# A change to a kernel

A Trainium2 kernel in Tile. Each change is traced through the code before it is run; then its result is given, and at the end why.

## The inputs

From the reference program:

~~~python
kernel_name = 'mk_gnn_resnorm_d1_gnn_r8_36cd62'
_drawn_inputs = setup_inputs
def setup_inputs(seed: int=0):
    np.random.seed(seed)
    _w = jnp.asarray
    def _rec_inputs():
        import jax
        import jax.numpy as jnp
        _gk = jax.random.key(seed)
        x = -0.000202 + 1 * jax.random.normal(jax.random.fold_in(_gk, 1), (12500, 128), jnp.float32)
        _s = jax.random.randint(jax.random.fold_in(_gk, 2), (100000,), 0, 12500, jnp.int32)
        _d = jax.random.randint(jax.random.fold_in(_gk, 3), (100000,), 0, 12500, jnp.int32)
        _loop = jnp.arange(12500, dtype=jnp.int32)
        src = jnp.concatenate([_s, _d, _loop])
        dst = jnp.concatenate([_d, _s, _loop])
        _o = jnp.argsort(dst, stable=True)
        src = src[_o]
        dst = dst[_o]
        edge_attr_128 = -4.21973e-05 + 0.999841 * jax.random.normal(jax.random.fold_in(_gk, 11), (212500, 128), jnp.float32)
        return (x, src, dst, edge_attr_128)
    x, src, dst, edge_attr_128 = _rec_inputs()
    def _L0_gnn_setup():
        import jax, jax.numpy as jnp
        import numpy as np
        NUM_HEADS = 8
        BN_EPS = 1e-05
        ATTN_EPS = 1e-06
        key = jax.random.key(seed)
        N, E, D = (6250, 75000, 128)
        ks = jax.random.split(key, 7)
        s = 1.0 / np.sqrt(D).astype(np.float32)
        return {'x': jax.random.normal(ks[0], (N, D), jnp.float32), 'edge_attr': jax.random.normal(ks[1], (E, D), jnp.float32), 'WQ': jax.random.normal(ks[2], (D, D), jnp.float32) * s, 'WK': jax.random.normal(ks[3], (D, D), jnp.float32) * s, 'WV': jax.random.normal(ks[4], (D, D), jnp.float32) * s, 'WE': jax.random.normal(ks[5], (D, D), jnp.float32) * s, 'bn_gamma': jnp.ones((D,), jnp.float32), 'bn_beta': jnp.zeros((D,), jnp.float32), 'edge_index': jax.random.randint(ks[6], (2, E), 0, N, dtype=jnp.int32)}
    _L0_gnn_all = _L0_gnn_setup()
    _L0_gnn_in = {k: v for k, v in _L0_gnn_all.items() if k in ('WQ', 'WK', 'WV', 'WE', 'bn_gamma', 'bn_beta')}
    del _L0_gnn_all
    return {'x': x, 'src': src, 'dst': dst, 'edge_attr_128': edge_attr_128, 'L0_gnn_WQ': _L0_gnn_in['WQ'], 'L0_gnn_WK': _L0_gnn_in['WK'], 'L0_gnn_WV': _L0_gnn_in['WV'], 'L0_gnn_WE': _L0_gnn_in['WE'], 'L0_gnn_bn_gamma': _L0_gnn_in['bn_gamma'], 'L0_gnn_bn_beta': _L0_gnn_in['bn_beta']}
def setup_inputs(seed=0):
    import zlib
    import numpy as np
    out = dict(_drawn_inputs(seed))
    spreads = {'L0_gnn_bn_gamma': (1.0, 0.2), 'L0_gnn_bn_beta': (0.0, 0.1)}
    factors = {}
    for name, (base, spread) in spreads.items():
        noise = np.random.default_rng([zlib.crc32(name.encode()), seed]).standard_normal(out[name].shape)
        drawn = base * np.exp(spread * noise) if base else spread * noise
        out[name] = jnp.asarray(drawn.astype(out[name].dtype))
    for name, factor in factors.items():
        out[name] = (out[name] * factor).astype(out[name].dtype)
    return out
~~~

## The kernel

This version passes the check below.

~~~python
from contextlib import ExitStack
import concourse.bass as bass
import concourse.tile as tile
from concourse import mybir
from concourse.bass import ds
from concourse._compat import with_exitstack
F32 = mybir.dt.float32
BF16 = mybir.dt.bfloat16
I32 = mybir.dt.int32
AF = mybir.ActivationFunctionType
OP = mybir.AluOpType
AX = mybir.AxisListType
ET = mybir.EngineType
P = 128
H = 8
DH = 16
W = P + H
G = 8
CH = 512
NSLOT = 9
NX = 8
EARLY = 4
RUN = 27
ROWS = 8
FIRST_ROW = 5
ROW_LAG = 3
LAST = [5]
def plan(N, T):
    last = list(LAST)
    n, r = divmod(T - sum(last), G)
    assert n > 1
    if r == 1:
        last[0] += 1
    sizes = [G] * n + [r] * (r > 1) + last
    starts = [sum(sizes[:g]) for g in range(len(sizes))]
    cuts = list(range(0, N - 64, CH)) + [N - 64, N]
    due = {}
    thr = [0.0] * len(sizes)
    for j, c in enumerate(cuts[1:]):
        need = (c + (64 if c < N - CH else 24)) * T
        g = next((g for g, t in enumerate(starts) if t * N >= need), None)
        if g is not None:
            due.setdefault(g, []).append(j)
            thr[g] = float(c)
    return sizes, starts, cuts, due, thr
def row_groups(sizes):
    span = P // ROWS + ROW_LAG
    return list(range(max(FIRST_ROW + span, NX), sizes.count(G), P // ROWS))
@with_exitstack
def gnn_kernel(
    ctx: ExitStack,
    tc: tile.TileContext,
    x: bass.AP,
    xT: bass.AP,
    src: bass.AP,
    rsrc: bass.AP,
    dst: bass.AP,
    dstb: bass.AP,
    eaT: bass.AP,
    wq: bass.AP,
    wk: bass.AP,
    wv: bass.AP,
    we: bass.AP,
    gamma: bass.AP,
    beta: bass.AP,
    thr: bass.AP,
    out: bass.AP,
    slow_only: bool = False,
):
    nc = tc.nc
    N, D = out.shape
    T = src.shape[1]
    NG = dstb.shape[1]
    sizes, starts, cuts, due, _ = plan(N, T)
    NCH = len(cuts) - 1
    assert D == P and NG == len(sizes)
    ctx.enter_context(tc.manual_schedule())
    consts = ctx.enter_context(tc.tile_pool(name="consts", bufs=1))
    dram = ctx.enter_context(tc.tile_pool(name="dram", bufs=1, space=bass.MemoryType.DRAM))
    rows = ctx.enter_context(tc.tile_pool(name="rows", bufs=1))
    lps = ExitStack()
    wp = lps.enter_context(tc.tile_pool(name="work", bufs=2))
    psp = lps.enter_context(tc.tile_pool(name="psum", bufs=1, space=bass.MemoryType.PSUM))
    kvd = dram.tile([N, 2 * P], F32, name="kvd")
    nxg = min(NX, sum(k == G for k in sizes))
    srcs = consts.tile([P, T], I32, name="srcs")
    nc.scalar.dma_start(srcs[:, :nxg * G], src[:, :nxg * G])
    w_kv = consts.tile([P, 2 * P], F32, name="w_kv")
    nc.sync.dma_start(w_kv[:, :P], wk)
    nc.sync.dma_start(w_kv[:, P:], wv)
    hx = consts.tile([P, N + P], F32, name="hx")
    cut = min(RUN * G, sizes.count(G) * G)
    loaded = [0]
    def load_xT(upto):
        while loaded[0] < min(upto, N):
            c = loaded[0]
            n = min(512 if c < 1024 else 1024, N - c)
            nc.sync.dma_start(hx[:, c:c + n], xT[:, c:c + n])
            loaded[0] += n
    load_xT(1024)
    base_i = consts.tile([P, NG], I32, name="base_i")
    rel_i = consts.tile([P, T], I32, name="rel_i")
    rel = rel_i.bitcast(F32)
    w_q = consts.tile([P, P], F32, name="w_q")
    w_e = consts.tile([P, P], F32, name="w_e")
    gb = consts.tile([P, 2], F32, name="gb")
    def load_rest():
        nc.scalar.dma_start(base_i, bass.AP(tensor=dstb.tensor, offset=dstb.offset, ap=[[0, P], [1, NG]]))
        nc.scalar.dma_start(rel_i[:, :cut], dst[:, :cut])
        nc.scalar.dma_start(row_ids, rsrc)
        nc.scalar.dma_start(w_q, wq)
        nc.scalar.dma_start(w_e, we)
        nc.scalar.dma_start(srcs[:, nxg * G:cut], src[:, nxg * G:cut])
    def load_last():
        nc.scalar.dma_start(rel_i[:, cut:], dst[:, cut:])
        nc.scalar.dma_start(srcs[:, cut:], src[:, cut:])
        nc.scalar.dma_start(gb[:, 0:1], gamma)
        nc.scalar.dma_start(gb[:, 1:2], beta)
    io_i = wp.tile([P, 4, P], I32, name="xt", bufs=2)[:, 0, :]
    nc.gpsimd.iota(io_i, pattern=[[1, P]], base=0, channel_multiplier=0)
    pi_i = consts.tile([P, 1], I32, name="pi_i")
    nc.gpsimd.iota(pi_i, pattern=[[0, 1]], base=0, channel_multiplier=1)
    iota = consts.tile([P, P], F32, name="iota")
    nc.vector.tensor_copy(iota, io_i)
    piota = consts.tile([P, 1], F32, name="piota")
    nc.vector.tensor_copy(piota, pi_i)
    ident = consts.tile([P, P], F32, name="ident")
    nc.vector.tensor_scalar(ident, iota, piota, None, op0=OP.is_equal)
    ident_b = consts.tile([P, P], BF16, name="ident_b")
    nc.vector.tensor_copy(ident_b, ident)
    cent = consts.tile([P, P], F32, name="cent")
    nc.vector.tensor_scalar(cent, ident, -1.0 / P, None, op0=OP.add)
    ones = consts.tile([P, 1], F32, name="ones")
    nc.vector.memset(ones, 1.0)
    eps = consts.tile([P, 1], F32, name="eps")
    nc.vector.memset(eps, 1e-5)
    nc.vector.memset(hx[:, N:], 0.0)
    stats = consts.tile([P, NCH, 6], F32, name="stats")
    KV, XG, SLOT, PAIR = {}, {}, {}, {}
    free = list(range(NSLOT))
    pending = list(range(nxg, NG))
    table = [False]
    def slot(i):
        return rows.tile([P, 2 * G * P], F32, name=f"slot{i}")
    def kv_view(g, t):
        SLOT[g] = t[0]
        v = t[1].rearrange("p (g d) -> p g d", d=2 * P)
        KV[g] = lambda a, b, c, n=P: (v[:, a:b, c:c + n] if g not in by_row or b < G else
                                      by_row[g][:, :, c:c + n])
    def gather(out, table, e):
        nc.gpsimd.indirect_dma_start(out=out, out_offset=None, in_=table,
                                     in_offset=bass.IndirectOffsetOnAxis(ap=srcs[:, e:e + 1], axis=0))
    by_row = {g: None for g in row_groups(sizes)}
    fill = {}
    for k, g in enumerate(by_row):
        for i in range(P // ROWS):
            fill[g - ROW_LAG - P // ROWS + i] = (g, k, i)
    row_ids = consts.tile([P // ROWS, len(by_row) * ROWS], I32, name="row_ids")
    def parts(g, a, b):
        return [(a, b - 1), (b - 1, b)] if g in by_row and b == G else [(a, b)]
    def fetch_rows(g, k, i):
        if i == 0:
            by_row[g] = rows.tile([P, 1, 2 * P], F32, name="byrow", bufs=2)
        _, ids = nc.values_load_multi_w_load_instructions(
            row_ids[i:i + 1, k * ROWS:(k + 1) * ROWS], engines=(ET.SP,), min_val=0, max_val=N - 1,
            skip_runtime_bounds_check_because="node ids")
        for p, r in enumerate(ids, i * ROWS):
            nc.sync.dma_start(by_row[g][p:p + 1, 0, :], kvd[ds(r, 1), :])
    def load_kv():
        while free and pending and table[0]:
            g = pending.pop(0)
            i = free.pop(0)
            kv_view(g, (i, slot(i)))
            for j in range(sizes[g] - (g in by_row)):
                gather(KV[g](j, j + 1, 0, 2 * P).rearrange("p a d -> p (a d)"), kvd, starts[g] + j)
    for g in range(nxg):
        if g % 2 == 0:
            PAIR[g // 2] = free.pop(0)
            t = slot(PAIR[g // 2])
        XG[g] = t[:, (g % 2) * G * P:(g % 2 + 1) * G * P].rearrange("p (g d) -> p g d", d=P)
        for j in range(G):
            gather(XG[g][:, j, :], x, g * G + j)
    turn = [0]
    def evac(o, i, act=None):
        turn[0] += 1
        if act or (act is None and turn[0] % 2):
            nc.scalar.activation(o, i, AF.Copy)
        else:
            nc.vector.tensor_copy(o, i)
    def wide():
        t = psp.tile([P, 4, P], F32, name=("ps_e", "ps_q")[turn[0] % 2], bufs=2)
        return t.rearrange("p (a b) d -> p a (b d)", b=2)
    def turned():
        return psp.tile([P, 4, P], F32, name="ps_t", bufs=2)
    XT = {}
    def turn_x(g, a, act=None):
        XT[g, a] = wp.tile([P, 4, P], F32, name="xt", bufs=2)
        ps = turned()
        for j in range(4):
            nc.tensor.transpose(ps[:, j, :], XG[g][:, a + j, :], ident)
        evac(XT[g, a], ps, act)
    def project(g, a, ps_kv, act=None):
        for c in (0, 2):
            ps = ps_kv()
            for j in (0, 1):
                nc.tensor.matmul(ps[:, j, :], XT[g, a][:, c + j, :], w_kv, start=True, stop=True)
            evac(KV[g](a + c, a + c + 2, 0, 2 * P), ps, act)
        if a and (g % 2 or g == nxg - 1):
            free.append(PAIR[g // 2])
            load_kv()
    def within(f, g):
        if 0 <= g < NG:
            f(g)
    runs = []
    for g, k in enumerate(sizes):
        if runs and runs[-1][2] == k and runs[-1][1] - runs[-1][0] < RUN:
            runs[-1][1] = g + 1
        else:
            runs.append([g, g + 1, k])
    def vw(a, r):
        return a[:, starts[r[0]]:starts[r[0]] + (r[1] - r[0]) * r[2]].rearrange("p (g k) -> p g k", k=r[2])
    def bc(a, r):
        return a[:, r[0]:r[1], None].to_broadcast([P, r[1] - r[0], r[2]])
    base_f = consts.tile([P, NG], F32, name="base_f")
    lim = consts.tile([P, NG], F32, name="lim")
    keep = consts.tile([P, NG], F32, name="keep")
    carry = consts.tile([P, NG], F32, name="carry")
    def locate():
        nc.vector.tensor_copy(base_f, base_i)
        nc.vector.tensor_sub(lim[:, :NG - 1], base_f[:, 1:], base_f[:, :NG - 1])
        nc.vector.memset(lim[:, NG - 1:], float(P))
        nc.vector.tensor_scalar(keep, lim, piota, None, op0=OP.is_gt)
        nc.vector.tensor_scalar(carry, lim, piota, None, op0=OP.is_equal)
        nc.vector.tensor_scalar(lim, lim, float(P - 1), None, op0=OP.min)
    def place(r):
        nc.vector.tensor_copy(vw(rel, r), vw(rel_i, r))
        nc.vector.tensor_tensor(vw(rel, r), vw(rel, r), bc(base_f, r), op=OP.subtract)
    mv = consts.tile([P, 2], F32, name="mv")
    ab = consts.tile([P, 2], F32, name="ab")
    def norm_factors():
        nc.vector.bn_aggr(mv, stats)
        nc.scalar.activation(ab[:, 0:1], mv[:, 1:2], AF.Sqrt, bias=eps)
        nc.vector.reciprocal(ab[:, 0:1], ab[:, 0:1])
        nc.vector.tensor_mul(ab[:, 0:1], ab[:, 0:1], gb[:, 0:1])
        nc.vector.tensor_mul(ab[:, 1:2], ab[:, 0:1], mv[:, 0:1])
        nc.vector.tensor_sub(ab[:, 1:2], gb[:, 1:2], ab[:, 1:2])
    def shift_tiles():
        t = rows.tile([P, 4, 2 * P], F32, name="t", bufs=4)
        shift3, rows3 = t[:, 0, :65], t[:65, 1, :P // 2].bitcast(BF16)
        nc.vector.memset(rows3, 0.0)
        nc.vector.memset(shift3, 0.0)
        for r in (0, 32, 64):
            nc.vector.memset(rows3[r:r + 1, :], 1.0)
        return rows3, shift3
    warm = consts.tile([P, 1], F32, name="warm")
    bad = consts.tile([P, len(runs) + 1], F32, name="bad")
    bad_i = consts.tile([1, 1], I32, name="bad_i")
    def check(i):
        if i < len(runs):
            tmp = wp.tile([P, 4, P], F32, name="xt", bufs=2).rearrange("p a b -> p (a b)")[:, :RUN * G] \
                .rearrange("p (g k) -> p g k", k=G)
            r = runs[i]
            v = tmp[:, :r[1] - r[0], :r[2]]
            nc.vector.tensor_tensor(v, vw(rel, r), bc(lim, r), op=OP.is_gt)
            nc.vector.scalar_tensor_tensor(v, vw(rel, r), 0.0, v, op0=OP.is_lt, op1=OP.add,
                                           accum_out=bad[:, i:i + 1])
        elif i == len(runs):
            t, thr_s = (wp.tile([P, 4, P], F32, name="xt", bufs=2).rearrange("p a b -> p (a b)")[0:1, :NG]
                        for _ in range(2))
            assert NG <= 4 * P
            nc.sync.dma_start(thr_s, thr)
            nc.vector.memset(bad[:, i:], 0.0)
            nc.vector.tensor_tensor(t, base_f[0:1, :], thr_s, op=OP.is_lt)
            nc.vector.tensor_reduce(bad[0:1, i:], t, axis=AX.X, op=OP.add)
        elif i == len(runs) + 1:
            t = wp.tile([P, 1], F32, name="bad1", bufs=1)
            nc.vector.tensor_reduce(t, bad, axis=AX.X, op=OP.add)
            if slow_only:
                nc.vector.memset(t, 1.0)
            ps = psp.tile([P, P], F32, name="ps_m", bufs=1)
            nc.tensor.matmul(ps[0:1, 0:1], t, ones, start=True, stop=True)
            nc.vector.tensor_copy(bad_i, ps[0:1, 0:1])
    B4 = 4 * P
    NY = -(-N // B4)
    XR = {}
    todo = list(range(NY))
    def width(i):
        return min(B4, N - i * B4)
    def load_x():
        t = slot(free.pop(0))
        for k in range(4):
            if todo:
                i = todo.pop(0)
                XR[i] = t[:, k * B4:(k + 1) * B4]
                nc.sync.dma_start(XR[i][:, :width(i)], xT[:, i * B4:i * B4 + width(i)])
    EA, OH, OT, Q3, XW, BASE, MSG, QE, EH, OS, AT, AGG, OB = ({} for _ in range(13))
    def nt(g):
        return sizes[g]
    def halves(g):
        n = nt(g)
        return [(0, min(4, n))] + ([(4, n)] if n > 4 else [])
    def load(g):
        n = nt(g)
        EA[g] = wp.tile([P, G, P], F32, name="ea", bufs=3)
        nc.sync.dma_start(EA[g][:, :n, :].rearrange("p a b -> p (a b)"),
                          eaT[:, starts[g] * P:(starts[g] + n) * P])
    def project_main(g):
        half = [rows.tile([P, 4, 2 * P], F32, name="t", bufs=4) for _ in range(2)]
        KV[g] = lambda a, b, c, n=P: half[a // 4][:, a % 4:a % 4 + b - a, c:c + n]
        turn_x(g, 0, True)
        turn_x(g, 4, True)
        yield
        for a in (0, 4):
            project(g, a, lambda: turned().rearrange("p (a b) d -> p a (b d)", b=2), True)
            yield
    def q_window(g):
        b = nc.values_load(base_i[0:1, g:g + 1], engines=(ET.Activation,), min_val=0, max_val=N,
                           skip_runtime_bounds_check_because="a node id")
        BASE[g] = b
        XW[g] = wp.tile([P, P], F32, name="xw", bufs=4)
        nc.scalar.activation(XW[g], hx[:, ds(b, P)], AF.Copy)
    def onehot(g):
        n = nt(g)
        OB[g] = wp.tile([P, G, P], BF16, name="ob", bufs=2)
        nc.vector.tensor_tensor(OB[g][:, :n, :], iota[:, None, :].to_broadcast([P, n, P]),
                                rel[:, starts[g]:starts[g] + n, None].to_broadcast([P, n, P]), op=OP.is_equal)
    def transposes(g):
        n = nt(g)
        OT[g] = wp.tile([P, G, P], BF16, name="ot", bufs=2)
        ps = psp.tile([P, G, P], BF16, name="ps_t", bufs=2)
        for j in range(n):
            nc.tensor.transpose(ps[:, j, :], OB[g][:, j, :], ident_b)
        nc.scalar.activation(OT[g][:, :n, :], ps[:, :n, :], AF.Copy)
    def widen(g):
        n = nt(g)
        OH[g] = wp.tile([P, G, P], F32, name="oh", bufs=2)
        nc.scalar.activation(OH[g][:, :n, :], OB[g][:, :n, :], AF.Copy)
    PQ, QR = {}, {}
    def q_mm(g):
        PQ[g] = psp.tile([P, P], F32, name="ps_m", bufs=1)
        nc.tensor.matmul(PQ[g], XW[g], w_q, start=True, stop=True)
    def q_hi(g):
        Q3[g] = wp.tile([P, 3, P], BF16, name="q3", bufs=2)
        nc.scalar.activation(Q3[g][:, 0, :], PQ[g], AF.Copy, scale=0.25)
    def q_mid(g):
        QR[g] = wp.tile([P, P], F32, name="qr", bufs=1)
        nc.vector.scalar_tensor_tensor(QR[g], PQ[g], 0.25, Q3[g][:, 0, :], op0=OP.mult, op1=OP.subtract)
        nc.scalar.activation(Q3[g][:, 1, :], QR[g], AF.Copy)
    def q_lo(g):
        nc.vector.tensor_sub(Q3[g][:, 2, :], QR[g], Q3[g][:, 1, :])
    def ehqe(g):
        steps = project_main(g) if g < nxg and g not in SLOT else iter(())
        next(steps, None)
        if g:
            within(q_mm, g + 1)
            within(q_hi, g + 1)
        QE[g], EH[g] = [], []
        for i, (a, b) in enumerate(halves(g)):
            if i:
                yield
            next(steps, None)
            eh = psp.tile([P, 4, P], F32, name="ps_e", bufs=2)
            qe = psp.tile([P, 4, P], F32, name="ps_q", bufs=2)
            for j in range(a, b):
                for k in range(3):
                    nc.tensor.matmul(qe[:, j - a, :], OT[g][:, j, :], Q3[g][:, k, :],
                                     start=(k == 0), stop=(k == 2))
            for j in range(a, b):
                nc.tensor.matmul(eh[:, j - a, :], EA[g][:, j, :], w_e, start=True, stop=True)
            QE[g].append(qe)
            EH[g].append(eh)
    PR, SS, RZ = {}, {}, {}
    def products(g):
        PR[g] = wp.tile([P, G, P], F32, name="p", bufs=1)
        for i, (a, b) in enumerate(halves(g)):
            for c, d in parts(g, a, b):
                nc.vector.tensor_tensor(PR[g][:, c:d, :], KV[g](c, d, 0), QE[g][i][:, c - a:d - a, :], op=OP.mult)
        for i, (a, b) in enumerate(halves(g)):
            nc.vector.tensor_tensor(PR[g][:, a:b, :], PR[g][:, a:b, :], EH[g][i][:, :b - a, :], op=OP.mult)
    def scores(g):
        n = nt(g)
        SS[g] = wp.tile([P, G, H], F32, name="s", bufs=1)
        nc.vector.tensor_reduce(SS[g][:, :n, :], PR[g][:, :n, :].rearrange("p t (h d) -> p t h d", d=DH),
                                axis=AX.X, op=OP.add)
    def clip_exp(g):
        n = nt(g)
        nc.vector.tensor_scalar(SS[g][:, :n, :], SS[g][:, :n, :], 5.0, -5.0, op0=OP.min, op1=OP.max)
        MSG[g] = wp.tile([P, G, W], F32, name="msg", bufs=1)
        nc.scalar.activation(MSG[g][:, :n, P:], SS[g][:, :n, :], AF.Exp)
        if g == NG - 1:
            nc.scalar.activation(warm, eps, AF.Sqrt)
    def message(g):
        for a, b in (halves(g) if g < nxg and g not in SLOT else parts(g, 0, sizes[g])):
            nc.vector.tensor_tensor(
                MSG[g][:, a:b, :P].rearrange("p t (h d) -> p t h d", d=DH),
                KV[g](a, b, P).rearrange("p t (h d) -> p t h d", d=DH),
                MSG[g][:, a:b, P:, None].to_broadcast([P, b - a, H, DH]), op=OP.mult)
        if g in SLOT:
            free.append(SLOT[g])
            load_kv()
    def gather_sum(g):
        n = nt(g)
        AGG[g] = psp.tile([P, W], F32, name="ps_a", bufs=1)
        for j in range(n):
            if g and j == n - 1:
                nc.tensor.matmul(AGG[g][0:1, :], carry[:, g - 1:g], OS[g - 1], start=False, stop=False)
            nc.tensor.matmul(AGG[g], OH[g][:, j, :], MSG[g][:, j, :], start=(j == 0), stop=(j == n - 1))
    def sums_out(g):
        OS[g] = wp.tile([P, W], F32, name="os", bufs=2)
        nc.scalar.activation(OS[g], AGG[g], AF.Copy)
    def denom(g):
        RZ[g] = wp.tile([P, H], F32, name="rz", bufs=2)
        nc.vector.tensor_scalar(RZ[g], OS[g][:, P:], 1e-6, None, op0=OP.add)
    def recip(g):
        nc.vector.reciprocal(RZ[g], RZ[g])
    def attn(g):
        AT[g] = wp.tile([P, P], F32, name="at", bufs=1)
        nc.vector.scalar_tensor_tensor(
            AT[g].rearrange("p (h d) -> p h d", d=DH), OS[g][:, :P].rearrange("p (h d) -> p h d", d=DH),
            keep[:, g:g + 1], RZ[g][:, :, None].to_broadcast([P, H, DH]), op0=OP.mult, op1=OP.mult)
    def add_x(g):
        ps = psp.tile([P, P], F32, name="ps_m", bufs=1)
        nc.tensor.matmul(ps, AT[g], ident, start=True, stop=False)
        nc.tensor.matmul(ps, ident, XW[g], start=False, stop=True)
        nc.scalar.activation(hx[:, ds(BASE[g], P)], ps, AF.Copy)
    def bn_part(j):
        nc.vector.bn_stats(stats[:, j, :], hx[:, cuts[j]:cuts[j + 1]])
    NB = -(-N // P)
    def table_rows(b):
        t = rows.tile([P, 4, 2 * P], F32, name="t", bufs=4)
        for q in range(b, min(b + 4, NB), 2):
            ps = wide()
            m = min(2, NB - q)
            for i in range(m):
                n = min(P, N - (q + i) * P)
                nc.tensor.matmul(ps[:n, i, :], hx[:, (q + i) * P:(q + i) * P + n], w_kv, start=True, stop=True)
            fl = min(m, N // P - q)
            if fl:
                evac(t[:, q - b:q - b + fl, :], ps[:, :fl, :])
            if fl < m:
                nc.vector.tensor_copy(t[:n, q - b + fl, :], ps[:n, fl, :])
        full = min(4, N // P - b)
        if full > 0:
            nc.sync.dma_start(kvd[b * P:(b + full) * P, :].rearrange("(c p) d -> p c d", p=P), t[:, :full, :])
        if b + 4 > N // P and N % P:
            r0 = N // P * P
            nc.sync.dma_start(kvd[r0:N, :], t[:N - r0, N // P - b, :])
    NQ = -(-NB // 4)
    early = min(EARLY, nxg)
    piece = {}
    for k in range(2 * early):
        piece.setdefault(3 + k * (NQ - 4) // (2 * early), []).append((k // 2, 4 * (k % 2)))
    steps = [[(locate,)], [(place, runs[0])], [(onehot, 0), (q_window, 0)], [(transposes, 0), (q_mm, 0), (q_hi, 0)],
             [(q_mid, 0)], [(q_lo, 0), (q_window, 1), (onehot, 1)], [(transposes, 1), (q_mm, 1), (q_hi, 1)],
             [(q_mid, 1)], [(q_lo, 1)]]
    first_step = min(NQ // 3, NQ - len(steps))
    for q in range(NQ):
        load_xT((q + 5) * 4 * P)
        if q == 2:
            load_rest()
        for g, a in piece.get(q, []):
            if a == 0:
                i = free.pop(0)
                kv_view(g, (i, slot(i)))
            turn_x(g, a)
        table_rows(4 * q)
        for g, a in piece.get(q, []):
            project(g, a, wide)
        if q == NQ - 4:
            within(load, 0)
        k = q - first_step
        if 0 <= k < len(steps):
            for f, *a in steps[k]:
                f(*a)
    within(q_window, 2)
    table[0] = True
    load_kv()
    within(load, 1)
    within(load, 2)
    widen(0)
    for _ in ehqe(0):
        pass
    done = set()
    first_check, every = NG // 8, max(1, NG // (2 * len(runs) + 4))
    assert first_check + every * (len(runs) + 1) < NG
    for g in range(NG + 1):
        within(load, g + 3)
        if g in fill:
            fetch_rows(*fill[g])
        within(sums_out, g - 1)
        halves_left = ehqe(g + 1) if g + 1 < NG else iter(())
        next(halves_left, None)
        within(products, g)
        within(scores, g)
        within(denom, g - 1)
        within(clip_exp, g)
        for _ in halves_left:
            pass
        within(recip, g - 1)
        within(q_mid, g + 2)
        within(attn, g - 1)
        within(widen, g + 1)
        within(onehot, g + 2)
        within(transposes, g + 2)
        within(q_lo, g + 2)
        within(message, g)
        if g == 2:
            load_last()
        for r in runs[1:]:
            if g == max(0, r[0] - 10):
                place(r)
        if g >= first_check and (g - first_check) % every == 0:
            check((g - first_check) // every)
        while free and todo and not pending:
            load_x()
        within(add_x, g - 1)
        within(q_window, g + 3)
        within(gather_sum, g)
        if g == NG // 2:
            three = shift_tiles()
        if g == NG - 2:
            flag = [nc.values_load(bad_i[0:1, 0:1], min_val=0, max_val=1 << 20,
                                   skip_runtime_bounds_check_because="a count")]
        for j in due.get(g, []):
            bn_part(j)
            done.add(j)
    for j in range(NCH):
        if j not in done:
            bn_part(j)
    norm_factors()
    lps.close()
    with tc.If(flag[0] != 0):
        any_order(tc, N, T, hx, xT, src, dst, eaT, w_q, w_e, kvd, dram, ident, stats, cuts)
        norm_factors()
    fin = ctx.enter_context(tc.tile_pool(name="fin", bufs=3))
    fps = ctx.enter_context(tc.tile_pool(name="fps", bufs=8, space=bass.MemoryType.PSUM))
    Y, PY, V = {}, {}, {}
    pairs = [[i] for i in range(min(2, NY))] + [list(range(i, min(i + 2, NY))) for i in range(2, NY - 1, 2)]
    if pairs[-1][-1] < NY - 1:
        pairs.append([NY - 1])
    if len(pairs[-1]) > 1 and width(NY - 1) < B4:
        pairs[-1:] = [[NY - 2], [NY - 1]]
    def blocks(i):
        n = width(i)
        return [(k, min(P, n - k * P)) for k in range(-(-n // P))]
    rows3, shift3 = three
    nc.vector.tensor_copy(shift3[:, 0:65:32], ab[:, 1:2].to_broadcast([P, 3]))
    row_ps = fps.tile([P, 4, P], F32, name="ps_y", bufs=8)[:65, 0, :]
    nc.tensor.matmul(row_ps, shift3, cent, start=True, stop=True)
    row = fin.tile([65, P], BF16, name="row", bufs=1)
    rest = fin.tile([65, P], F32, name="rest", bufs=1)
    def shift_row():
        nc.vector.tensor_copy(row, row_ps)
        nc.vector.tensor_sub(rest, row_ps, row)
        nc.vector.tensor_copy(row[32:33], rest[32:33])
        nc.vector.tensor_copy(row[64:65], rest[64:65])
        nc.vector.tensor_sub(row[64:65], rest[64:65], row[64:65])
    def residual(i):
        c, n = i * B4, width(i)
        Y[i] = fin.tile([P, B4], F32, name="y", bufs=6)
        y, h = Y[i][:, :n], hx[:, c:c + n]
        if i in on_vector:
            nc.vector.scalar_tensor_tensor(y, h, ab[:, 0:1], XR[i][:, :n], op0=OP.mult, op1=OP.add)
        else:
            eng = nc.gpsimd if i else nc.vector
            eng.tensor_scalar(y, h, ab[:, 0:1], ab[:, 1:2], op0=OP.mult, op1=OP.add)
            eng.tensor_tensor(y, y, XR[i][:, :n], op=OP.add)
        if i == 0:
            shift_row()
    def centred(i):
        PY[i] = fps.tile([P, 4, P], F32, name="ps_y", bufs=8)
        whole = i in on_vector
        if whole:
            nc.tensor.matmul(PY[i], rows3, row[:, None, :].to_broadcast([65, 4, P]), start=True, stop=False)
        for k, m in blocks(i):
            nc.tensor.matmul(PY[i][:m, k, :], Y[i][:, k * P:k * P + m], cent, start=not whole,
                             stop=(k == 3 or not whole))
    def variance(p):
        v = fin.tile([P, 2, 4, 2], F32, name="v", bufs=4)
        V[p[0]] = v
        sq = fin.tile([P, P], F32, name="sq")
        if blocks(p[-1])[-1][1] < P:
            nc.vector.memset(v, 1.0)
        for h, i in enumerate(p):
            if i in by_stats:
                bn = fin.tile([P, 4, 6], F32, name="bn", bufs=2)
                for k in range(4):
                    nc.vector.bn_stats(bn[:, k, :], PY[i][:, k, :])
                for k in range(4):
                    nc.vector.bn_aggr(v[:, h, k, :], bn[:, k, :])
            else:
                for k, m in blocks(i):
                    nc.scalar.activation(sq[:m], PY[i][:m, k, :], AF.Square, scale=P ** -0.5,
                                         accum_out=v[:m, h, k, 1:2])
        nc.scalar.activation(spread(p), spread(p), AF.Sqrt, bias=eps)
    def spread(p):
        nb = len(blocks(p[-1]))
        return V[p[0]][:, :len(p), :nb, 1]
    def scaled(p):
        v = V[p[0]]
        nc.vector.reciprocal(spread(p), spread(p))
        o = fin.tile([P, 2, 4, P], F32, name="o")
        for h, i in enumerate(p):
            bl = blocks(i)
            c, fb = i * B4, sum(m == P for _, m in bl)
            if fb:
                nc.vector.tensor_tensor(o[:, h, :fb, :], PY[i][:, :fb, :],
                                        v[:, h, :fb, 1:2].to_broadcast([P, fb, P]), op=OP.mult)
                nc.sync.dma_start(out[c:c + fb * P, :].rearrange("(c p) d -> p c d", p=P), o[:, h, :fb, :])
            for k, m in bl[fb:]:
                nc.vector.tensor_scalar(o[:m, h, k, :], PY[i][:m, k, :], v[:m, h, k, 1:2], None, op0=OP.mult)
                nc.sync.dma_start(out[c + k * P:c + k * P + m, :], o[:m, h, k, :])
    on_vector = {i for i in range(2, NY, 2) if width(i) == B4}
    by_stats = {i for i in range(5, NY, 8) if width(i) == B4}
    for i in range(len(pairs) + 4):
        for f, k in ((residual, i), (centred, i - 1), (variance, i - 1), (scaled, i - 2)):
            if 0 <= k < len(pairs):
                if f in (residual, centred):
                    for c in pairs[k]:
                        f(c)
                else:
                    f(pairs[k])
def any_order(tc, N, T, hx, xT, src, dst, eaT, w_q, w_e, kvd, dram, ident, stats, cuts):
    nc = tc.nc
    NB = -(-N // P)
    qd = dram.tile([NB * P + P, P], F32, name="qd")
    acc = dram.tile([NB * P + P, W], F32, name="acc")
    with tc.tile_pool(name="ao", bufs=1) as ap, \
            tc.tile_pool(name="ao_ps", bufs=1, space=bass.MemoryType.PSUM) as pp:
        nc.sync.dma_start(hx[:, :N], xT)
        zero = ap.tile([P, W], F32, name="zero")
        nc.vector.memset(zero, 0.0)
        for b in range(NB + 1):
            nc.sync.dma_start(acc[b * P:(b + 1) * P, :], zero)
            qs = ap.tile([P, P], F32, name="qs", bufs=2)
            if b < NB:
                n = min(P, N + P - b * P)
                ps = pp.tile([P, P], F32, name="ps_q", bufs=2)
                nc.tensor.matmul(ps[:n], hx[:, b * P:b * P + n], w_q, start=True, stop=True)
                nc.vector.tensor_copy(qs[:n], ps[:n])
            else:
                nc.vector.memset(qs, 0.0)
            nc.sync.dma_start(qd[b * P:(b + 1) * P, :], qs)
        si = ap.tile([P, 1], I32, name="si")
        di = ap.tile([P, 1], I32, name="di")
        df = ap.tile([P, 1], F32, name="df")
        ea = ap.tile([P, P], F32, name="ea1")
        kv = ap.tile([P, 2 * P], F32, name="kv1")
        qe = ap.tile([P, P], F32, name="qe1")
        ac = ap.tile([P, W], F32, name="ac1")
        sel = ap.tile([P, P], F32, name="sel")
        s = ap.tile([P, H], F32, name="s1")
        msg = ap.tile([P, W], F32, name="msg1")
        with tc.For_i(0, T) as t:
            nc.sync.dma_start(si, src[:, ds(t, 1)])
            nc.sync.dma_start(di, dst[:, ds(t, 1)])
            nc.sync.dma_start(ea, eaT[:, ds(t * P, P)])
            nc.gpsimd.indirect_dma_start(out=kv, out_offset=None, in_=kvd,
                                         in_offset=bass.IndirectOffsetOnAxis(ap=si[:, :1], axis=0))
            nc.gpsimd.indirect_dma_start(out=qe, out_offset=None, in_=qd,
                                         in_offset=bass.IndirectOffsetOnAxis(ap=di[:, :1], axis=0))
            nc.gpsimd.indirect_dma_start(out=ac, out_offset=None, in_=acc,
                                         in_offset=bass.IndirectOffsetOnAxis(ap=di[:, :1], axis=0))
            nc.vector.tensor_copy(df, di)
            dt = pp.tile([P, P], F32, name="ps_d")
            nc.tensor.transpose(dt, df.to_broadcast([P, P]), ident)
            nc.vector.tensor_scalar(sel, dt, df, None, op0=OP.is_equal)
            eh = pp.tile([P, P], F32, name="ps_e1")
            nc.tensor.matmul(eh, ea, w_e, start=True, stop=True)
            nc.vector.scalar_tensor_tensor(qe, qe, 0.25, kv[:, :P], op0=OP.mult, op1=OP.mult)
            nc.vector.tensor_tensor(qe, qe, eh, op=OP.mult)
            nc.vector.tensor_reduce(s, qe.rearrange("p (h d) -> p h d", d=DH), axis=AX.X, op=OP.add)
            nc.vector.tensor_scalar(s, s, 5.0, -5.0, op0=OP.min, op1=OP.max)
            nc.scalar.activation(msg[:, P:], s, AF.Exp)
            nc.vector.tensor_tensor(
                msg[:, :P].rearrange("p (h d) -> p h d", d=DH), kv[:, P:].rearrange("p (h d) -> p h d", d=DH),
                msg[:, P:, None].to_broadcast([P, H, DH]), op=OP.mult)
            sm = pp.tile([P, W], F32, name="ps_s")
            nc.tensor.matmul(sm, sel, msg, start=True, stop=True)
            nc.vector.tensor_add(ac, ac, sm)
            nc.gpsimd.indirect_dma_start(out=acc, out_offset=bass.IndirectOffsetOnAxis(ap=di[:, :1], axis=0),
                                         in_=ac, in_offset=None)
        for b in range(NB):
            n = min(P, N - b * P)
            a = ap.tile([P, W], F32, name="a", bufs=2)
            nc.sync.dma_start(a, acc[b * P:(b + 1) * P, :])
            r = ap.tile([P, H], F32, name="r", bufs=2)
            nc.vector.tensor_scalar(r, a[:, P:], 1e-6, None, op0=OP.add)
            nc.vector.reciprocal(r, r)
            at = ap.tile([P, P], F32, name="at1", bufs=2)
            nc.vector.tensor_tensor(
                at.rearrange("p (h d) -> p h d", d=DH), a[:, :P].rearrange("p (h d) -> p h d", d=DH),
                r[:, :, None].to_broadcast([P, H, DH]), op=OP.mult)
            ps = pp.tile([P, P], F32, name="ps_q", bufs=2)
            nc.tensor.transpose(ps, at, ident)
            nc.vector.tensor_add(hx[:, b * P:b * P + n], hx[:, b * P:b * P + n], ps[:, :n])
        for j in range(len(cuts) - 1):
            nc.vector.bn_stats(stats[:, j, :], hx[:, cuts[j]:cuts[j + 1]])
def lay_out(x, src, dst, edge_attr_128, L0_gnn_WQ, L0_gnn_WK, L0_gnn_WV, L0_gnn_WE, L0_gnn_bn_gamma,
            L0_gnn_bn_beta):
    import numpy as np
    x, src, dst, ea = (np.asarray(a) for a in (x, src, dst, edge_attr_128))
    N, E = x.shape[0], src.shape[0]
    T = -(-E // P)
    sizes, starts, _, _, thr = plan(N, T)
    def tiles(a, fill):
        p = np.full((T * P,), fill, np.int32)
        p[:E] = a
        return np.ascontiguousarray(p.reshape(T, P).T)
    sp = tiles(src, 0)
    rsrc = [sp[:, starts[g] + G - 1].reshape(P // ROWS, ROWS) for g in row_groups(sizes)]
    eaT = np.zeros((P, T * P), np.float32)
    eaT[:, :E] = ea.T
    return {
        "x": np.ascontiguousarray(x),
        "xT": np.ascontiguousarray(x.T),
        "src": sp,
        "rsrc": np.ascontiguousarray(np.concatenate(rsrc, axis=1)),
        "dst": tiles(dst, N),
        "dstb": np.ascontiguousarray(dst[None, [t * P for t in starts]]),
        "eaT": eaT,
        "wq": np.asarray(L0_gnn_WQ), "wk": np.asarray(L0_gnn_WK),
        "wv": np.asarray(L0_gnn_WV), "we": np.asarray(L0_gnn_WE),
        "gamma": np.asarray(L0_gnn_bn_gamma).reshape(P, 1),
        "beta": np.asarray(L0_gnn_bn_beta).reshape(P, 1),
        "thr": np.asarray([thr], np.float32),
    }
def kernel(**inputs):
    import numpy as np
    import concourse.bacc as bacc
    from concourse.bass_utils import run_bass_kernel_spmd
    N = np.asarray(inputs["x"]).shape[0]
    arrays = lay_out(**inputs)
    nc = bacc.Bacc("TRN2", target_bir_lowering=False, num_devices=1)
    args = [nc.dram_tensor(k, a.shape, mybir.dt.from_np(a.dtype), kind="ExternalInput").ap()
            for k, a in arrays.items()]
    args.append(nc.dram_tensor("out", (N, P), F32, kind="ExternalOutput").ap())
    with tile.TileContext(nc) as tc:
        gnn_kernel(tc, *args)
    r = run_bass_kernel_spmd(nc, [arrays], core_ids=[0])
    return r.results[0]["out"]
~~~

## The check

Each version is built for the chip and then run in the instruction-level simulator with its race detector on. The run must end, and the outputs must be finite and agree with the reference within bounds. A version can fail by a data race, a semaphore race, a deadlock, NaN or inf, wrong values, a read of memory that it has not written, or a refusal by the build. The simulator fills memory that was never written with NaN and refuses most reads of bytes that still belong to an earlier tile. Tile gives a tile its slot at its first write; tiles of one tag take their slots in the order in which the code first writes them, while other ready work may be reordered; a deadlock over slots is found when the kernel is built.

## Change 1, to the kernel above

~~~diff
--- before.py
+++ after.py
@@ -21,7 +21,7 @@
 NX = 8
 EARLY = 4
 RUN = 27
-ROWS = 8
+ROWS = 16
 FIRST_ROW = 5
 ROW_LAG = 3
 LAST = [5]
@@ -43,9 +43,14 @@
             due.setdefault(g, []).append(j)
             thr[g] = float(c)
     return sizes, starts, cuts, due, thr
+def row_plan(sizes):
+    n = P // ROWS
+    first = max(FIRST_ROW + n + ROW_LAG, NX)
+    sp = [(g, True, g - ROW_LAG - n) for g in range(first, sizes.count(G), n)]
+    act = [(g, False, g - ROW_LAG - 2 * n) for g in range(first + n + n // 2, sizes.count(G), 2 * n)]
+    return sorted(sp + act)
 def row_groups(sizes):
-    span = P // ROWS + ROW_LAG
-    return list(range(max(FIRST_ROW + span, NX), sizes.count(G), P // ROWS))
+    return [g for g, _, _ in row_plan(sizes)]
 @with_exitstack
 def gnn_kernel(
     ctx: ExitStack,
@@ -107,7 +112,6 @@
     def load_rest():
         nc.scalar.dma_start(base_i, bass.AP(tensor=dstb.tensor, offset=dstb.offset, ap=[[0, P], [1, NG]]))
         nc.scalar.dma_start(rel_i[:, :cut], dst[:, :cut])
-        nc.scalar.dma_start(row_ids, rsrc)
         nc.scalar.dma_start(w_q, wq)
         nc.scalar.dma_start(w_e, we)
         nc.scalar.dma_start(srcs[:, nxg * G:cut], src[:, nxg * G:cut])
@@ -151,21 +155,28 @@
         nc.gpsimd.indirect_dma_start(out=out, out_offset=None, in_=table,
                                      in_offset=bass.IndirectOffsetOnAxis(ap=srcs[:, e:e + 1], axis=0))
     by_row = {g: None for g in row_groups(sizes)}
-    fill = {}
-    for k, g in enumerate(by_row):
-        for i in range(P // ROWS):
-            fill[g - ROW_LAG - P // ROWS + i] = (g, k, i)
-    row_ids = consts.tile([P // ROWS, len(by_row) * ROWS], I32, name="row_ids")
+    ids_of = {}
+    sp_fill, act_fill = {}, {}
+    for k, (g, sp, at) in enumerate(row_plan(sizes)):
+        n = ROWS if sp else ROWS // 2
+        for i in range(P // n):
+            (sp_fill if sp else act_fill)[at + i] = (g, k, i)
     def parts(g, a, b):
         return [(a, b - 1), (b - 1, b)] if g in by_row and b == G else [(a, b)]
-    def fetch_rows(g, k, i):
+    def fetch_rows(g, k, i, sp):
+        eng = nc.sync if sp else nc.scalar
+        n = ROWS if sp else ROWS // 2
         if i == 0:
-            by_row[g] = rows.tile([P, 1, 2 * P], F32, name="byrow", bufs=2)
+            by_row[g] = rows.tile([P, 4, 2 * P], F32, name="t", bufs=4)[:, 0:1, :] if sp else \
+                rows.tile([P, 1, 2 * P], F32, name="byrow", bufs=2)
+            ids_of[g] = rows.tile([P // ROWS, ROWS], I32, name="ids" if sp else "aids", bufs=2)
+            eng.dma_start(ids_of[g], rsrc[:, k * ROWS:(k + 1) * ROWS])
+        p0 = i * n
         _, ids = nc.values_load_multi_w_load_instructions(
-            row_ids[i:i + 1, k * ROWS:(k + 1) * ROWS], engines=(ET.SP,), min_val=0, max_val=N - 1,
-            skip_runtime_bounds_check_because="node ids")
-        for p, r in enumerate(ids, i * ROWS):
-            nc.sync.dma_start(by_row[g][p:p + 1, 0, :], kvd[ds(r, 1), :])
+            ids_of[g][p0 // ROWS:p0 // ROWS + 1, p0 % ROWS:p0 % ROWS + n], engines=(ET.SP if sp else ET.Activation,),
+            min_val=0, max_val=N - 1, skip_runtime_bounds_check_because="node ids")
+        for p, r in enumerate(ids, p0):
+            eng.dma_start(by_row[g][p:p + 1, 0, :], kvd[ds(r, 1), :])
     def load_kv():
         while free and pending and table[0]:
             g = pending.pop(0)
@@ -245,7 +256,7 @@
         nc.vector.tensor_mul(ab[:, 1:2], ab[:, 0:1], mv[:, 0:1])
         nc.vector.tensor_sub(ab[:, 1:2], gb[:, 1:2], ab[:, 1:2])
     def shift_tiles():
-        t = rows.tile([P, 4, 2 * P], F32, name="t", bufs=4)
+        t = slot(free.pop(0))[:, :4 * P].rearrange("p (a b) -> p a b", b=P)
         shift3, rows3 = t[:, 0, :65], t[:65, 1, :P // 2].bitcast(BF16)
         nc.vector.memset(rows3, 0.0)
         nc.vector.memset(shift3, 0.0)
@@ -481,12 +492,13 @@
     for _ in ehqe(0):
         pass
     done = set()
+    three = None
     first_check, every = NG // 8, max(1, NG // (2 * len(runs) + 4))
     assert first_check + every * (len(runs) + 1) < NG
     for g in range(NG + 1):
         within(load, g + 3)
-        if g in fill:
-            fetch_rows(*fill[g])
+        if g in sp_fill:
+            fetch_rows(*sp_fill[g], True)
         within(sums_out, g - 1)
         halves_left = ehqe(g + 1) if g + 1 < NG else iter(())
         next(halves_left, None)
@@ -515,8 +527,10 @@
             load_x()
         within(add_x, g - 1)
         within(q_window, g + 3)
+        if g in act_fill:
+            fetch_rows(*act_fill[g], False)
         within(gather_sum, g)
-        if g == NG // 2:
+        if three is None and free and not todo:
             three = shift_tiles()
         if g == NG - 2:
             flag = [nc.values_load(bad_i[0:1, 0:1], min_val=0, max_val=1 << 20,
~~~

### Trace

1. Hunks in order.
- `ROWS` 8 to 16: `P // ROWS` = 8; `rsrc` becomes [8, 16 per group].
- `row_plan`, `row_groups`: SP groups and ACT groups, with fill start trips.
- `load_rest`: the `row_ids` DMA is removed.
- `fetch_rows`: SP tiles from tag `t` (bufs=4), ACT tiles from `byrow` (bufs=2); new tags `ids`, `aids` (bufs=2); id DMA per group; register loads on SP (16) or ACT (8); row DMAs from `nc.sync` or `nc.scalar`.
- `shift_tiles`: tile taken from a `slot{i}` instead of `t`.
- Main loop: `sp_fill` at the top, `act_fill` after `q_window`, new trigger for `three`.

2. Sizes. E = 212500, T = 1661. `divmod(1656, 8)` = (207, 0), so sizes = 207 eights and one 5; NG = 208, nxg = 8, NY = 25.

3. Plan. n = 8, first = max(5+8+3, 8) = 16. SP groups 16, 24, ..., 200 (24 groups), at = g-11: fills 5..12, 13..20, ..., 189..196, disjoint. ACT groups range(28, 207, 16) = 28, 44, ..., 204 (12 groups), at = g-19, 16 trips each: 9..24, 25..40, ..., 185..200, disjoint. ACT groups are 4 mod 8, SP groups 0 mod 8, so no group appears twice. All are below 207, so all have size G, which `parts` requires.

4. Indices. `lay_out` reshapes column `starts[g]+G-1` to (8, 16) and concatenates in `row_groups` order, the same sorted order that gives k. Partition p's id is at [p//16, k*16 + p%16]. SP trip i: p0 = 16i, slice [i, 0:16], rows 16i..16i+15. ACT trip i=1: p0 = 8, slice [0, 8:16]; i=15: p0 = 120, slice [7, 8:16], rows 120..127. All 128 partitions are written, each with its own edge's id. `ids_of[g]` is written in full by the DMA at i = 0 before the first register load; Tile tracks that dependency as it did for `row_ids`.

5. Is `by_row[g]` set and filled before it is read? `KV[g]` looks it up lazily. The first use is `products(g)` on trip g. SP fill ends at g-4; ACT fill ends at g-19+15 = g-4. `load_kv` skips the last gather for every g in `by_row` (keys exist from the start), and `parts` splits (4,8) into (4,7),(7,8) and (0,8) into (0,7),(7,8). The view `[:, 0:1, :]` is [P,1,256], the shape of the old tile. Only written bytes are read.

6. Tag `t`, four slots. Writers in code order: 25 `table_rows` tiles, then `project_main` halves. `early` = 4 puts groups 0..3 in SLOT, so `project_main` runs for g = 4..7, inside `ehqe(g)` on trip g-1. `half[0]` is written after the second `next(steps)`, `half[1]` after the third. Each is released after `message(g)` on trip g.
- Trip 3: h4a, h4b.
- Trip 4: h5a, h5b (four live); `message(4)` frees two.
- Trip 5 top: byrow16 takes one (h5a, h5b, byrow16). `ehqe(6)` first part writes h6a: four live. `products(5)`, `scores`, `clip_exp(5)` follow. Then `for _ in halves_left` writes h6b: a fifth tile, with h5a, h5b, byrow16, h6a live.

7. Can h6b get a slot? h5a and h5b are read last by `message(5)`, later in trip 5 on VectorE. byrow16 lives until `message(16)`. So h6b's first write, `evac(KV[g](a + c, ...), ps, act)` with act=True, on ScalarE, needs `message(5)` done. In the passing code trip 5 held exactly h5a, h5b, h6a, h6b, which fits four; the change adds the fifth.

8. What does `message(5)` need? Data: `MSG[5]` from `clip_exp(5)`'s Exp, which precedes the h6b evac on ScalarE, and h5. Neither depends on h6b. The question is the queue order. VectorE work between `clip_exp(5)` and `message(5)`: `recip(4)`, `q_mid(7)`, `attn(4)`, `onehot(7)`, `q_lo(7)`.
- `q_lo(7)` reads `Q3[7][:, 1, :]`, written in `q_mid(7)` by `nc.scalar.activation(Q3[g][:, 1, :], QR[g], AF.Copy)`. In code order that ScalarE instruction comes after the h6b evac.
- `onehot(7)` writes OB[7] (tag `ob`, bufs=2): OB[5] was last read by `widen(5)` on trip 4, so the slot is free.
The Trainium skill, page "PSUM — Partial Sum Buffer", states that ScalarE and VectorE queues are strict FIFO. In program order the cycle is: ScalarE h6b evac waits for `message(5)`; `message(5)` sits behind `q_lo(7)` on VectorE; `q_lo(7)` waits for the ScalarE copy behind the h6b evac.

9. Does reordering break the cycle? The kernel enters `tc.manual_schedule()` at its top; its body is not printed. Its name and the kernel's hand-placed interleaving point to code order being kept per engine, in which case step 8's cycle is closed and found at build. If ready work is reordered, `message(5)` can issue ahead of `q_lo(7)`: its data needs are met, it frees h5a and h5b, and h6b proceeds.

10. Under that reordering, trip 6: live byrow16, h6a, h6b; h7a makes four; h7b needs `message(6)`, whose inputs come from `products(6)`, which needs `QE[6][1]` and h6b, all from trip 5. That resolves the same way. So the pure data graph has no cycle; the cycle rests on queue order. The same pinch recurs on trip 6 with `q_lo(8)`.

11. Later trips on `t`. byrow16 lives 5..16, byrow24 13..24, byrow32 21..32: two live at most, four slots suffice. `byrow`: 28 lives 9..28, 44 lives 25..44, 60 from 41: two live, bufs=2 holds, since `message(28)` precedes trip 41. `ids`/`aids` tiles end at their last register load, before the second successor starts.

12. `shift_tiles`. `pending` empties near trip 198. `load_x` takes 4 of 25 per slot, 7 slots in total; 9 slots exist, so two remain. Slots free one per trip; the seventh `load_x` falls near trip 205, and the next freed slot by trip 207 makes `free and not todo` true, within g ≤ 208. `three` is set before the tail. The popped slot's earlier tile ended at its `message`; `shift3` (floats 0..64) and `rows3` (floats 128..191, 65 partitions, 128 bf16) are disjoint and both memset before use. Shapes match the old ones.

13. Space. `row_ids` was 12 groups × 8 × 4 = 384 B; `ids` and `aids` add four 64 B slots. The total does not grow. HWDGE DMAs from ScalarE are legal; register demand is 16 on SP and 8 on ACT beside the live `BASE` values, and the Trainium skill does not say what the limit is, so a refusal stays a minor possibility.

14. Weighing. Indices, writes-before-reads and the moved shift tile all close. The open fault is the fifth live tile of tag `t` on trip 5: byrow16 takes a slot at its first row DMA, and h6b then waits on `message(5)`, which under the manual schedule stands behind `q_lo(7)`, itself waiting on a ScalarE copy queued after h6b's evac. This would be met at build, ahead of anything in simulation. A register refusal ranks below it; a pass needs the scheduler to lift `message(5)` forward. The forecast is a deadlock over the `t` slots.

Verdict before the run: it deadlocks (chance of passing: 17 in 100).

### Result

The version deadlocked.

~~~text
DeadlockException: Deadlock detected!
Tile slot3_1857 (needed by I-1860, InstDMACopy from kernel.py::155) is waiting for a slot of tag 'slot3' (without tag= or offset=, a tile's tag is its name) of pool 'rows' (bufs=1); all of that tag's slots are held by slot3_252.
Tile t_1612 (needed by I-1672, InstActivation from kernel.py::198) is waiting for a slot of tag 't' (without tag= or offset=, a tile's tag is its name) of pool 'rows' (bufs=4); all of that tag's slots are held by t_1403, t_1404, t_1557, t_1611.
Tile ps_t_1706 (needed by I-1707, InstMatmult from kernel.py::343) is waiting for a slot of tag 'ps_t' (without tag= or offset=, a tile's tag is its name) of pool 'psum' (bufs=2); all of that tag's slots are held by ps_t_1669, ps_t_1673.
Tile ea_1940 (needed by I-1941, InstDMACopy from kernel.py::316) is waiting for a slot of tag 'ea' (without tag= or offset=, a tile's tag is its name) of pool 'work' (bufs=3); all of that tag's slots are held by ea_1399, ea_1555, ea_1738.
If the tiles on a line above must be live at the same time, raise bufs= for their tag or give some of them another tag.
  line 752, in kernel: with tile.TileContext(nc) as tc:
~~~

## Trying a fix

Steps 6 to 8 found it: `t_1612` is h6b, and `t_1403`, `t_1404`, `t_1557`, `t_1611` are likely h5a, h5b, byrow16, h6a. A repair must keep SP row tiles out of `t` until h7b has its slot; moving `FIRST_ROW` shifts the whole plan consistently.

~~~diff
--- before.py
+++ after.py
@@ -23,5 +23,5 @@
 RUN = 27
 ROWS = 16
-FIRST_ROW = 5
+FIRST_ROW = 7
 ROW_LAG = 3
 LAST = [5]
~~~

Trip 6 holds only four halves; trip 7 opens with h7a, h7b and the first row tile. SP groups become 18 to 202 and ACT groups 30 to 206, still 24 and 12, disjoint and below 207; fills end four trips before use. Later `t` and `byrow` hold two live tiles each. The `slot3` line follows from `turn_x(7, 4)` being stuck. Register pressure, space or a fault the first one hid remain the risk, smaller than the case for a pass. Chance of passing: 80 in 100.

The patched version passed the check.

The run confirms that the shifted plan builds and passes in the simulator; it was not run on a chip. The patch cures the fault for the check. It keeps the 24 SP and 12 ACT groups and moves every fill two trips later. The pass does not prove the queue chain of step 8. Keeping SP row tiles out of `t` until h7b has its slot is not the only repair: as the message says, a larger `bufs=` or a tag of their own for the row tiles would also remove the fifth tile, if SBUF has the room (not run). In the `slot3` line, the last reads of `slot3_252` are the transposes of `turn_x(7, 4)`, which come before `project(7, 4, ...)` in the code.

## Why change 1 failed

The deciding rule, from the code and the message, is that a fifth tile of a four-slot tag needs a holder's last reader to run without waiting for the blocked write. Before the change, row tiles had their own tag, `byrow`, so on trips 3 to 7 the halves of `project_main` had `t` to themselves and peaked at four. By the same count a start on trip 6 would still need five (not run).

On a chip. The build stops while the instructions are being ordered, so no program exists and nothing reaches a chip.

The trace in hindsight. Steps 6 to 8 decided it, and the message's `t` line bears out their count. Step 9 left open whether reordering would rescue the slot, since the body of `tc.manual_schedule()` is not printed; the deadlock shows that the scheduler did not free it that way. Step 10's second pinch, on trip 6, was not reached in the failing version and is absent from the patched version. Step 13's register doubt is settled by the patched version, which has the same 16 and 8 loads.

To carry over. When a new long-lived tile joins an existing pool tag, count the tag's live tiles trip by trip over every trip on which the new tile and the old users overlap. If the count exceeds `bufs`, check whether the releasing reader depends on the blocked write, for example through its data or, where code order is kept per engine, because it is queued behind that write or behind work that waits for something queued after it.
